# A change to a kernel

A Trainium2 kernel in raw Bass. Each change is traced through the code before it is run; then its result is given, and at the end why.

## The inputs

From the reference program:

~~~python
kernel_name = 'mk_seq_preln_d1_jaxref_r8_e315f4'
~~~

The reference program's inputs, by name, type and shape:

~~~text
L0_attn_x: float32 [1, 2048, 128]
L0_attn_W_in: float32 [576, 128]
L0_attn_dw_weight: float32 [256, 4]
L0_attn_dw_bias: float32 [256]
L0_attn_W_bc: float32 [4096, 256]
L0_attn_W_out: float32 [128, 256]
L0_attn_skip: float32 [256]
L0_attn_A_log: float32 [32, 32]
L0_attn_dt_bias: float32 [32]
L0_ffn_W1: float32 [512, 128]
L0_ffn_b1: float32 [512]
L0_ffn_W2: float32 [128, 512]
L0_ffn_b2: float32 [128]
L0_ffn_scale: float32 []
~~~

## The kernel

This version passes the check below. Parts that the changes do not touch are left out, as marked.

~~~python
from contextlib import ExitStack
import numpy as np
import concourse.bass as bass
from concourse import mybir
F32 = mybir.dt.float32
BF16 = mybir.dt.bfloat16
ALU = mybir.AluOpType
ACT = mybir.ActivationFunctionType
P = 128
T = 2048
DM = 128
DI = 256
NH = 32
NS = 32
DH = DI // NH
KC = 4
FF = 512
L = 32
M = L // 2
TB = 256
NB = T // TB
CH = TB // L
G = NH // 4
GC = G * CH
HG = GC // 2
HU = HG * L
HALO = (KC - 1) * CH
TT = T // P
NQ = 4
U = G * TB
LN_EPS = 1e-5
NORM_EPS = 1e-8
DT_MIN, DT_MAX, K_MAX = 1e-4, 0.1, 0.5
FG = 4
FT = T // FG
def mixer_kernel(nc, a):
    with ExitStack() as ctx:
        def sb(name, shape, dt=F32):
            return ctx.enter_context(nc.sbuf_tensor(name, shape, dt))
        def sem(name):
            return ctx.enter_context(nc.semaphore(name))
# ... lines 42 to 44 left out
        w_conv = sb("w_conv", [P, KC, DI])
# ... lines 46 to 50 left out
        coef = sb("coef", [P, NH * NS])
        a_ch = sb("a_ch", [P, G])
        band = sb("band", [P, 60])
        ident = sb("ident", [P, P])
# ... lines 55 to 61 stand in the diff
        xn_pad = sb("xn_pad", [P, NB, HALO + TB])
        xn_flat = xn_pad[:, :, :].rearrange("p b t -> p (b t)")
        x1_flat = xn_flat[:, 0:T]
        x1 = x1_flat.rearrange("p (i d) -> p i d", d=DM)
# ... lines 66 to 75 left out
        AB = sb("AB", [P, 2, L + 1, GC])
        alpha, bt = AB[:, 0, 0:L], AB[:, 1]
        d_rows_of = bt.rearrange("p l a -> p (l a)").rearrange("p (a l) -> p a l", l=L + 1)
        rec_t = sb("rec_t", [P, 2, 2, 2, HG])
        ZS = sb("ZS", [P, 2, 2, L + 1, GC])
        Z, S = ZS[:, 0], ZS[:, 1]
        to_end = sb("to_end", [P, 2, 2, G, CH + 1])
        across = sb("across", [P, 2, 2, G, CH])
        part = sb("part", [P, 2, 2, G, CH])
        E = sb("E", [P, 2, 2, HU])
        C = sb("C", [P, 2, 2, HU])
        kin = sb("kin", [P, CH, 2, G, DH])
        hist = sb("hist", [P, CH, 2, G, DH])
        kraw = sb("kraw", [P, 2 * CH, 4 * DH])
# ... lines 90 to 94 left out
        SV = sb("SV", [P, 2, TB])
        carry = sb("carry", [P, 2, G, DH])
        ub = sb("ub", [P, GC, L])
        vb = sb("vb", [P, 4, 2, G, 4 * DH])
        VT = E[:, 1, 1, HU // 2:].rearrange("p (a c l) -> p a c l", a=2, l=L)
        raw_flat = raw[:, :, :, :].rearrange("p q h u -> p q (h u)")
# ... lines 101 to 103 left out
        ET = E[:, :, :, :].rearrange("p k h (a l) -> p k (h a) l", l=L)
        GM = [E[:, 0, gh].rearrange("p (a l) -> p a l", l=L) for gh in range(2)]
# ... lines 106 to 114 left out
        ln_stats = sq[:, 0, 0:TT * 6].rearrange("p (i s) -> p i s", s=6)
        xT4 = raw_flat[:, 0]
        xres = raw_flat[:, 2]
        xsplit = [raw_flat[:, 1].bitcast(BF16)[:, T * k:T * k + T] for k in range(2)]
        xsplit.append(raw_flat[:, 3].bitcast(BF16)[:, 0:T])
        xin = E[:, 0].rearrange("p a b -> p (a b)").rearrange("p (i d) -> p i d", d=DM)
# ... lines 121 to 136 stand in the diff
            return psf[:, 1024 * gh:1024 * gh + 1024]
# ... lines 138 to 141 left out
        zeroed = sem("zeroed")
# ... lines 143 to 149 left out
        d_mm = sem("d_mm")
# ... lines 151 to 154 left out
        local_mm = sem("local_mm")
# ... lines 156 to 165 left out
        rec_a = sem("rec_a")
        val_mm = sem("val_mm")
        gate_ready = sem("gate_ready")
        v_ready = sem("v_ready")
        vt_ready = sem("vt_ready")
        w_mm = sem("w_mm")
        sq_ready = sem("sq_ready")
        raw_ready = sem("raw_ready")
        nrm_mm = sem("nrm_mm")
# ... lines 175 to 178 left out
        sv_ready = sem("sv_ready")
# ... lines 180 to 185 left out
        psi_ready = sem("psi_ready")
# ... lines 187 to 189 left out
        gm_ready = sem("gm_ready")
# ... lines 191 to 198 left out
        out_mm = sem("out_mm")
# ... lines 200 to 205 stand in the diff
        copied2 = sem("copied2")
        outer = sem("outer")
        ffn_ready = sem("ffn_ready")
        biased = sem("biased")
        h_mm = sem("h_mm")
        h_ready = sem("h_ready")
        o_mm = sem("o_mm")
        o_step = sem("o_step")
        stored = sem("stored")
        REC = 2 * 2 * M
# ... lines 216 to 218 left out
        OPERAND = (0, 1, 3, 2)
# ... lines 220 to 233 stand in the diff
            w = tile[:, before[0], :, before[1], r] if len(tile.shape) == 5 else tile[:, before[0], before[1], r]
# ... lines 235 to 242 left out
        def _(sp):
# ... lines 244 to 273 left out
            def residual_rows(b):
                sp.wait_ge(x1_ready, b + 1)
                sp.dma_start(xt[:, :, :], xtiles[b]).then_inc(xt_loaded, 16)
# ... lines 277 to 287 left out
            for b in range(1, NB - 1):
                weights(b, 1)
                steps_of(b + 1)
# ... lines 291 to 310 stand in the diff
                pe.wait_ge(raw_ready, 16 * b)
                for half in range(2):
                    for tap in range(KC):
                        mm = pe.matmul(ps[:, bank, TB * half:TB * half + TB], w_conv[:, tap, P * half:P * half + P],
                                       xn_flat[:, CH * tap:][:, bass.ds(b * (HALO + TB), TB)],
                                       start=(tap == 0), stop=(tap == KC - 1))
                mm.then_inc(val_mm, 1)
            def gate(b):
                pe.wait_ge(raw_ready, 16 * b + 16)
                for half in range(2):
                    col = DI + P * half
                    mm = pe.matmul(ps[:, 6, TB * half:TB * half + TB], w_in[:, col:col + P],
                                   xn_flat[:, HALO:][:, bass.ds(b * (HALO + TB), TB)], start=True, stop=True)
                mm.then_inc(gate_mm, 1)
# ... lines 325 to 412 left out
            def chunk_inputs(b, gh):
# ... lines 414 to 419 left out
                for c in range(CH):
                    for comp in range(2):
                        for g4 in range(4):
                            gc = (4 * gh + g4) * CH + c
                            col = 4 * DH * (2 * c + comp)
                            mm = pe.matmul(ps[32 * g4:32 * g4 + 32, 5, col:col + 4 * DH], ET[:, comp, gc, :],
                                           ub[:, gc, :], start=True, stop=True)
                mm.then_inc(k_mm, 1)
            def inputs_moved(b, gh):
                pe.wait_ge(kraw_ready, 2 * b + gh + 1)
                by_group = ps[:, 5, :].rearrange("p (a g d) -> p a g d", g=4, d=DH)
                for r in range(4):
                    for j in range(4):
                        g4 = (j + r) % 4
                        mm = pe.matmul(by_group[32 * j:32 * j + 32, :, g4, :], ident[:, 32 * g4:32 * g4 + 32],
                                       kraw[:, :, DH * j:DH * j + DH], start=True, stop=True)
                mm.then_inc(kin_mm, 1)
            def scores(b, gh, part):
                if part == 0:
# ... lines 439 to 473 stand in the diff
                    for g in range(G):
                        pe.matmul(out_rows(g, c), vb[:, c % 4, 0, g, :], C_rows[:, 0, g, c, :], start=False, stop=False)
                        mm = pe.matmul(out_rows(g, c), vb[:, c % 4, 1, g, :], C_rows[:, 1, g, c, :], start=False,
                                       stop=(c == CH - 1 and g >= 4))
                    mm.then_inc(y_mm, 1)
# ... lines 479 to 489 stand in the diff
                if before:
                    chunk_inputs(b - 1, 1)
# ... lines 492 to 520 left out
            def second_half(b, before, after):
                gate(b)
                if after:
# ... lines 524 to 538 stand in the diff
                inputs_moved(b, 0)
# ... lines 540 to 563 stand in the diff
                pe.transpose(psf[:, DM * i:DM * i + DM], xin[:, i, :], ident[:, :]).then_inc(pro_pe, 1)
            for i in range(TT):
                pe.wait_ge(pro_act, 1 + i // 4 + 1)
                mm = pe.matmul(psf[:, 2048 + 64 * i:2048 + 64 * i + 64],
                               xn_pad[:, i // 2, HALO + P * (i % 2):HALO + P * (i % 2) + P],
                               w_in[:, 2 * DI:], start=True, stop=True)
            mm.then_inc(pro_pe, 1)
            pe.wait_ge(pro, PRO_PAR)
            for i in range(TT):
# ... lines 573 to 595 stand in the diff
            pe.wait_ge(d_out, 1)
            value(0)
# ... lines 598 to 605 left out
            for b in range(1, NB - 1):
                first_half(b, True)
# ... lines 608 to 651 stand in the diff
                act.wait_ge(d_mm, 2 * b + 2 - gh)
                if gh == 1:
                    act.wait_ge(rec_a, REC * b)
                act.activation(d_rows_of[:, HG * gh:HG * gh + HG, 1:].rearrange("p (g c) l -> p g l c", c=CH),
                               over_time(psf[:, 512 * bank:512 * bank + 1024]), ACT.Copy).then_inc(d_out, 1)
            def d_copies(b):
                d_copy(b, 1)
                d_copy(b, 0)
# ... lines 660 to 674 left out
            def value(b, bank=7):
                act.wait_ge(val_mm, b + 1)
                if not isinstance(b, int) or b:
                    act.wait_ge(dtv_used, b)
                    act.wait_ge(sv_ready, 2 * b)
                for half in range(2):
                    act.activation(V[:, half, :], ps[:, bank, TB * half:TB * half + TB], ACT.Silu,
                                   bias=conv_b[:, half:half + 1]).then_inc(v_ready, 1)
            def gate(b):
                act.wait_ge(gate_mm, b + 1)
                act.wait_ge(yg_step, 2 * b)
                act.activation(by_chunk_rows(GS[:, :, :].rearrange("p h t -> p (h t)")), over_time(ps[:, 6, :]),
                               ACT.Silu).then_inc(gate_ready, 1)
            def skipped(b):
                act.wait_ge(v_ready, 2 * b + 2)
                if not isinstance(b, int) or b:
                    act.wait_ge(local_mm, b)
                for half in range(2):
                    act.activation(SV[:, half, :].rearrange("p (c l) -> p l c", l=L),
                                   V[:, half, :].rearrange("p (l c) -> p l c", c=CH), ACT.Copy,
                                   scale=skip[:, half:half + 1]).then_inc(sv_ready, 1)
            def square(b, gh, u):
                act.wait_ge(w_mm, 16 * b + 8 * gh + u + 1)
                if u >= 3:
                    act.wait_ge(nrm_mm, 8 * b + 4 * gh + (u - 3) // 2 + 1)
                elif u == 0 and (not isinstance(b, int) or b or gh):
                    act.wait_ge(nrm_mm, 8 * b + 4 * gh)
                act.activation(sq[:, u % 3, :], ps[:, 6 + u % 2, :], ACT.Square).then_inc(sq_ready, 1)
# ... lines 703 to 730 left out
            def own_values(b):
# ... lines 732 to 734 left out
                for j in range(4):
                    rows = slice(32 * j, 32 * j + 32)
                    act.activation(ub[rows, :, DH * j:DH * j + DH], ps[rows, 2, :].rearrange("p (a d) -> p a d", d=DH),
                                   ACT.Copy).then_inc(ub_ready, 1)
# ... lines 739 to 744 stand in the diff
                act.wait_ge(kin_mm, 2 * b + gh + 1)
                act.wait_ge(st_ready, 18 * b + 1)
                act.activation(kin[:, :, :, 4 * gh:4 * gh + 4, :].rearrange("p c k g d -> p c k (g d)"),
                               ps[:, 5, :].rearrange("p (c k m) -> p c k m", c=CH, k=2), ACT.Copy).then_inc(kin_ready, 1)
            def spread_states(b, c):
# ... lines 750 to 752 left out
                for j in range(4):
                    rows = slice(32 * j, 32 * j + 32)
# ... lines 755 to 760 stand in the diff
                    chunk_inputs(b - 1, 1)
                rows_out(b, 1, 2, 3)
                if before:
                    inputs_moved(b - 1, 1)
                rows_out(b, 1, 3, 4)
# ... lines 766 to 771 stand in the diff
                if not before:
                    act.wait_ge(ub_zero, 1)
                    act.wait_ge(vb_ready, 1)
# ... lines 775 to 797 stand in the diff
                logarithms(b)
# ... lines 799 to 814 left out
# ... lines 815 to 821 stand in the diff
# ... lines 822 to 825 left out
# ... lines 826 to 852 stand in the diff
                ec_of, own = EC * b + EH * gh, EP * b + 4 * gh
                pool.wait_ge(ec, ec_of + 6)
                pool.tensor_tensor(by_chunk_rows(raw[:, 0, gh]), over_time(T0), over_time(E[:, 1, gh]),
                                   ALU.subtract).then_inc(ec_pool, 1)
# ... lines 857 to 936 left out
            for q in range(2):
                for comp in range(2):
                    pool.memset(ZS[:, q, comp, M], 1.0 if q == comp else 0.0).then_inc(zeroed, 1)
            for i in range(2):
                for k in range(2):
# ... lines 942 to 951 stand in the diff
                    split_scales(b, 0)
# ... lines 953 to 964 left out
        def _(dve):
# ... lines 966 to 1027 left out
            def row_scales(b, part):
                n, own = RT * b + 2 * part, rt[0:64, :]
                dve.wait_ge(rt_step, n + 1)
                dve.reciprocal(own, own).then_inc(rt_step, 1)
# ... lines 1032 to 1084 left out
            def turn_b(b, gh):
                for comp in (1, 0):
                    dve.wait_ge(ec_pool, EP * b + 4 * gh + 2 - comp)
# ... lines 1088 to 1094 stand in the diff
                dve.wait_ge(y_mm, 8 * b + 8)
                dve.wait_ge(out_mm, b)
                dve.wait_ge(gate_ready, b + 1)
                dve.tensor_tensor(YG[:, :, :].rearrange("p h t -> p (h t)"), ps[:, 5, :],
                                  GS[:, :, :].rearrange("p h t -> p (h t)"), ALU.mult).then_inc(yg_step, 2)
            def residual(b):
                dve.wait_ge(out_mm, b + 1)
# ... lines 1102 to 1107 stand in the diff
                ins.then_inc(pro, 1)
# ... lines 1109 to 1160 left out
            for half in range(2):
                dve.wait_ge(pro_act, PRO_ACT - 2 + 2 * half)
                cols = slice(T // 2 * half, T // 2 * half + T // 2)
                hi, mid, lo = (xsplit[k][0:NH, cols] for k in range(3))
                link(dve.tensor_copy(hi, xT4[0:NH, cols]))
# ... lines 1166 to 1172 stand in the diff
                    if gh == 0 and before:
                        residual(b - 1)
# ... lines 1175 to 1192 stand in the diff
            block_steps(0, False, True)
# ... lines 1194 to 1247 stand in the diff
           "sel": (P, NH * NS), "band": (P, 60), "ident": (P, P), "causal": (P, L)}
def kernel(**inputs):
# ... lines 1250 to 1256 left out
    def halves(v):
# ... lines 1258 to 1281 left out
    args["x4b"] = nc.dram_tensor("x4b_scratch", (3 * NH, T), BF16, kind="Internal").ap()
# ... lines 1283 to 1286 left out
~~~

## The check

Each version is built for the chip and then run in the instruction-level simulator with its race detector on. The run must end, and the outputs must be finite and agree with the reference within bounds. A version can fail by a data race, a semaphore race, a deadlock, NaN or inf, wrong values, a read of memory that it has not written, or a refusal by the build. The simulator fills memory that was never written with NaN and refuses most reads of bytes that still belong to an earlier tile.

## Change 1, to the kernel above

~~~diff
--- before.py
+++ after.py
@@ -55,7 +55,10 @@
         causal = sb("causal", [P, L])
         one = sb("one", [P, 1])
         guard = sb("guard", [P, 1])
-        junk = sb("junk", [P, 1])
+        junk = sb("junk", [P, 2])
+        ln_guard = sb("ln_guard", [P, 1])
+        ln_off = sb("ln_off", [P, TT])
+        tok_stats = sb("tok_stats", [P, 2, 6])
         a_exp = sb("a_exp", [P, NS])
         ln_mv = sb("ln_mv", [P, TT, 2])
         ln_rstd = sb("ln_rstd", [P, TT])
@@ -121,16 +124,15 @@
         par = C[:, :].rearrange("p a b c -> p (a b c)")[:, 0:TT * 4 * NH].rearrange("p (i k h) -> p i k h", k=4, h=NH)
         tmpf = C[:, :].rearrange("p a b c -> p (a b c)")[:, 2048:4096].rearrange("p (k i h) -> p k i h", k=4, h=NH)
         wv = w_ring[:, :, :].rearrange("p a b -> p (a b)")
-        w1 = wv[:, 0:FF]
-        w2 = wv[:, FF:2 * FF].rearrange("p (b o) -> p b o", b=4)
-        b2b = wv[:, 1024:1152]
-        b1 = wv[:, 1152:1156]
-        scale = wv[:, 1156:1157]
-        lt = wv[:, 1280:1280 + 16 * DM]
-        hT = raw_flat[:, 2:4].rearrange("p k (b t) -> p k b t", b=4)
-        xn2 = ZS[:, 0].rearrange("p k a b -> p (k a b)")[:, 0:T].rearrange("p (i d) -> p i d", d=DM)
-        xn2T = ZS[:, 1].rearrange("p k a b -> p (k a b)")[:, 0:T]
-        yout = C[:, 0].rearrange("p a b -> p (a b)").rearrange("p (i d) -> p i d", d=DM)
+        hT = wv[:, 0:2048].rearrange("p (k b t) -> p k b t", k=2, b=4)
+        w1 = wv[:, 2048:2048 + FF]
+        w2 = wv[:, 2048 + FF:2048 + 2 * FF].rearrange("p (b o) -> p b o", b=4)
+        b2b = wv[:, 3072:3200]
+        b1 = wv[:, 3200:3204]
+        scale = wv[:, 3204:3205]
+        xn2 = wv[:, 3328:4096].rearrange("p (k i d) -> p k i d", k=3, d=DM)
+        xn2T = bt.rearrange("p l a -> p (l a)")
+        lt = (coef, w_conv[:, :, :].rearrange("p k i -> p (k i)"))
         ps = ctx.enter_context(nc.psum_tensor("ps", [P, 8, 512], F32))
         psf = ps[:, :, :].rearrange("p b c -> p (b c)")
         def slot(gh):
@@ -200,6 +202,12 @@
         x1_ready = sem("x1_ready")
         ffn_w = sem("ffn_w")
         lt_moved = sem("lt_moved")
+        ln_sum = sem("ln_sum")
+        ln_var = sem("ln_var")
+        rstd_ready = sem("rstd_ready")
+        rstd_step = sem("rstd_step")
+        norm_act = sem("norm_act")
+        norm_dve = sem("norm_dve")
         ln2 = sem("ln2")
         root2 = sem("root2")
         turned2 = sem("turned2")
@@ -220,14 +228,14 @@
         RT = 4
         UNITS = ((2, 0), (3, 0), (2, 1), (3, 1), (0, 0), (1, 0), (0, 1), (1, 1))
         LAST_USE = (7, 8, 3, 4)
+        UA = NB - 2
+        UE = NB - 3
         FREE = (None, None, 4, 7, 12, 14, EH + 4, EH + 7)
         PRO_XN = 2 * TT + 2 + 1
         PRO_EXP = 2 * TT + 2 + TT + 4 + 3
         PRO_PAR = PRO_EXP + 14
         PRO_SPLIT = PRO_PAR + 8
         PRO_ACT = 1 + 4 + 4 + 4
-        EARLY = TT - 2
-        LN_A = 3 * EARLY + 2
         def two_ways(tile, after, before, r):
             which, at = after
             v = tile[:, which, :, at, r] if len(tile.shape) == 5 else tile[:, which, at, r]
@@ -291,20 +299,24 @@
                 weights(b + 1, 0)
                 residual_rows(b)
             weights(NB - 1, 1)
-            residual_rows(NB - 1)
-            sp.wait_ge(w_mm, 16 * NB)
+            sp.wait_ge(w_mm, 16 * NB - 8 + max(LAST_USE[2:]))
             sp.dma_start(w1, a["w1"]).then_inc(ffn_w, 16)
             sp.dma_start(w2, a["w2"]).then_inc(ffn_w, 16)
             sp.dma_start(b2b, a["b2"].partition_broadcast(P)).then_inc(ffn_w, 16)
             sp.dma_start(b1, a["b1"]).then_inc(ffn_w, 16)
             sp.dma_start(scale, a["scale"].partition_broadcast(P)).then_inc(ffn_w, 16)
-            sp.wait_ge(ln2, 2 * EARLY + 3)
-            sp.dma_start(lt[0:1, :].rearrange("o (t d) -> o t d", d=DM), xn2[1:17, 0, :]).then_inc(lt_moved, 16)
+            sp.wait_ge(d_mm, 2 * NB)
+            sp.wait_ge(val_mm, NB)
+            sp.wait_ge(norm_act, 1)
+            for i in range(2):
+                sp.dma_start(lt[i][0:1, :].rearrange("o (t d) -> o t d", d=DM),
+                             xn2[1 + 8 * i:9 + 8 * i, 0, 0, :]).then_inc(lt_moved, 16)
+            residual_rows(NB - 1)
             yd = a["y"].rearrange("(i p) d -> p i d", p=P)
-            for f in range(FG):
-                sp.wait_ge(o_step, 2 * (f + 1))
-                sp.dma_start(yd[:, 4 * f:4 * f + 4, :], yout[:, 4 * f:4 * f + 4, :]).then_inc(stored, 16)
-            sp.wait_ge(stored, 16 * FG)
+            for u in range(NB):
+                sp.wait_ge(o_step, u + 1)
+                sp.dma_start(yd[:, 2 * u:2 * u + 2, :], x1[:, 2 * u:2 * u + 2, :]).then_inc(stored, 16)
+            sp.wait_ge(stored, 16 * NB)
         @block.tensor
         def _(pe):
             def value(b, bank=7):
@@ -439,35 +451,37 @@
                     pe.wait_ge(ec, EC * b + EH * gh + EH)
                     pe.wait_ge(ec_pool, EP * b + 4 * gh + 4)
                     pe.wait_ge(kin_ready, 2 * b + gh + 1)
-                    if gh == 1 and isinstance(b, int) and b + 1 == NB:
-                        pe.wait_ge(gate_ready, NB)
-                    elif gh == 1:
+                    if gh == 1 and b + 1 < NB:
                         pe.wait_ge(coef_used, 10 * b + 20)
                 elif part == 2 and gh == 0:
                     pe.wait_ge(gm_ready, 3 * b + 1)
                 pe.sem_inc(begun, 1)
                 for k in range(8 * part, 8 * part + 8):
-                    last = isinstance(b, int) and b + 1 == NB
-                    gc, bank = HG * gh + k, 5 if gh == 0 else 6 * last + k // 16
+                    gc, bank = HG * gh + k, 5 if gh == 0 else k // 16
                     for comp in range(2):
                         for j in range(4):
                             rows = slice(32 * j, 32 * j + 32)
                             mm = pe.matmul(ps[rows, bank, L * (k % 16):L * (k % 16) + L], EF[comp][rows, gc, :],
                                            C_rows[rows, comp, gc // CH, gc % CH, :], start=(comp == 0), stop=(comp == 1))
-                if part == 3 or (part == 1 and gh == 0):
+                if part == 3 or (part == 1 and (gh == 0 or b + 1 == NB)):
                     mm.then_inc(g_mm, 1)
             def out_rows(g, c):
                 return ps[32 * (g % 4):32 * (g % 4) + 32, 5, (g // 4) * TB + c * L:(g // 4) * TB + c * L + L]
-            def outputs_local(b):
-                pe.wait_ge(gm_ready, 3 * b + 3)
-                pe.wait_ge(sv_ready, 2 * b + 2)
-                for half in range(2):
-                    pe.matmul(ps[:, 5, TB * half:TB * half + TB], ident[:, :], SV[:, half, :], start=(half == 0), stop=False)
+            def outputs_local(b, halves=(0, 1)):
+                if 0 in halves:
+                    pe.wait_ge(sv_ready, 2 * b + 2)
+                    pe.wait_ge(gm_ready, 3 * b + 2)
+                    for half in range(2):
+                        pe.matmul(ps[:, 5, TB * half:TB * half + TB], ident[:, :], SV[:, half, :], start=(half == 0), stop=False)
+                if 1 in halves:
+                    pe.wait_ge(gm_ready, 3 * b + (3 if b + 1 < NB else 4))
                 for c in range(CH):
-                    for g in range(G):
-                        gc = g * CH + c
-                        mm = pe.matmul(out_rows(g, c), ub[:, gc, :], GM[gc // HG][:, gc % HG, :], start=False, stop=False)
-                mm.then_inc(local_mm, 1)
+                    for gh in halves:
+                        for g in range(4 * gh, 4 * gh + 4):
+                            gc = g * CH + c
+                            mm = pe.matmul(out_rows(g, c), ub[:, gc, :], GM[gh][:, gc % HG, :], start=False, stop=False)
+                if 1 in halves:
+                    mm.then_inc(local_mm, 1)
             def outputs_state(b, first):
                 pe.wait_ge(vb_ready, 8 * b + first + 5)
                 for c in range(first, first + 4):
@@ -479,11 +493,62 @@
             def projection(b):
                 pe.wait_ge(root, 2 * b + 4 if not isinstance(b, int) or b + 1 < NB else 2 * NB)
                 pe.wait_ge(yg_step, 2 * b + 2)
+                if b + 1 == NB:
+                    pe.wait_ge(copied2, NB - 1)
                 for i in range(2):
                     for half in range(2):
                         mm = pe.matmul(ps[:, 4, DM * i:DM * i + DM], YG[:, half, P * i:P * i + P], w_out[:, half, :],
                                        start=(half == 0), stop=(half == 1))
                 mm.then_inc(out_mm, 1)
+            def outer_products():
+                def token(t):
+                    i = (t - 1) % 8
+                    return lt[(t - 1) // 8][0:1, DM * i:DM * i + DM]
+                pe.wait_ge(lt_moved, 32)
+                pe.wait_ge(raw_ready, 16 * NB)
+                for r in range(4):
+                    pe.matmul(ps[:, 7, DM * r:DM * r + DM], token(2 + 2 * r), token(1 + 2 * r), start=True, stop=True)
+                pe.wait_ge(gate_ready, NB)
+                for r in range(4):
+                    out = ps[:, 6, :].rearrange("p (q o) -> p q o", q=4)[:, :, 32 * r:32 * r + 32]
+                    mm = pe.matmul(out, token(10 + 2 * r), token(9 + 2 * r).rearrange("o (k q) -> o q k", q=4),
+                                   start=True, stop=True)
+                mm.then_inc(outer, 1)
+            def turn_tokens(u):
+                pe.wait_ge(x1_ready, NB if u + 1 < NB else NB + 1)
+                if u:
+                    pe.wait_ge(copied2, u)
+                if u < UA:
+                    pe.wait_ge(norm_act, 2 * u + 2)
+                else:
+                    pe.wait_ge(norm_dve, 2 * (u - UA) + 2)
+                for i in range(2):
+                    mm = pe.transpose(ps[:, 4, DM * i:DM * i + DM], xn2[:, u % 3, i, :], ident[:, :])
+                mm.then_inc(turned2, 1)
+            def hidden(u):
+                pe.wait_ge(copied2, u + 1)
+                if u == 0:
+                    pe.wait_ge(ffn_ready, 2)
+                for hb in range(4):
+                    if u:
+                        pe.wait_ge(h_ready, 4 * u - 3 + hb)
+                    pe.matmul(ps[:, 6 + hb // 2, TB * (hb % 2):TB * (hb % 2) + TB], w1[:, P * hb:P * hb + P],
+                              xn2T[:, TB * u:TB * u + TB], start=True, stop=True).then_inc(h_mm, 1)
+            def back(u):
+                if u == 0:
+                    pe.wait_ge(ffn_w, 80)
+                else:
+                    pe.wait_ge(o_step, u)
+                out = ps[:, 4, TB:2 * TB]
+                pe.matmul(out, ident[:, :], x1_flat[:, TB * u:TB * u + TB], start=True, stop=False)
+                pe.matmul(out.rearrange("p (i d) -> p i d", d=DM), ident[:, :],
+                          b2b.unsqueeze(1).broadcast_to([P, 2, DM]), start=False, stop=False)
+                for hb in range(4):
+                    pe.wait_ge(h_ready, 4 * u + hb + 1)
+                    for i in range(2):
+                        mm = pe.matmul(out[:, DM * i:DM * i + DM], hT[:, u % 2, hb, P * i:P * i + P],
+                                       w2[:, hb, :], start=False, stop=(hb == 3))
+                mm.then_inc(o_mm, 1)
             def first_half(b, before):
                 product(b, 1, 0)
                 product(b, 1, 1)
@@ -524,15 +589,14 @@
                     value(b + 1)
                 if before:
                     projection(b - 1)
-                if after:
-                    d_rows(b + 1, 1)
+                if not after:
+                    return last_half(b)
+                d_rows(b + 1, 1)
                 scale(b, 2)
-                if after:
-                    d_rows(b + 1, 0)
+                d_rows(b + 1, 0)
                 scale(b, 3)
-                if after:
-                    product(b + 1, 0, 0)
-                    product(b + 1, 0, 1)
+                product(b + 1, 0, 0)
+                product(b + 1, 0, 1)
                 scale(b, 4)
                 chunk_inputs(b, 0)
                 scale(b, 5)
@@ -540,24 +604,69 @@
                 scores(b, 0, 0)
                 scores(b, 0, 1)
                 scale(b, 6)
-                if after:
-                    product(b + 1, 0, 2)
-                    sums(b + 1, 0, 0)
+                product(b + 1, 0, 2)
+                sums(b + 1, 0, 0)
                 scores(b, 0, 2)
                 scale(b, 7)
-                if after:
-                    product(b + 1, 0, 3)
+                product(b + 1, 0, 3)
                 scores(b, 0, 3)
-                if after:
-                    product(b + 1, 0, 4)
-                    sums(b + 1, 0, 1)
-                if after:
-                    product(b + 1, 0, 5)
-                    dt_rows(b + 1)
-                    product(b + 1, 0, 6)
-                    sums(b + 1, 0, 2)
-                    product(b + 1, 0, 7)
-                    sums(b + 1, 0, 3)
+                product(b + 1, 0, 4)
+                sums(b + 1, 0, 1)
+                product(b + 1, 0, 5)
+                dt_rows(b + 1)
+                product(b + 1, 0, 6)
+                sums(b + 1, 0, 2)
+                product(b + 1, 0, 7)
+                sums(b + 1, 0, 3)
+            def last_half(b):
+                outer_products()
+                scale(b, 2)
+                turn_tokens(0)
+                scale(b, 3)
+                hidden(0)
+                turn_tokens(1)
+                back(0)
+                scale(b, 4)
+                hidden(1)
+                chunk_inputs(b, 0)
+                scale(b, 5)
+                inputs_moved(b, 0)
+                turn_tokens(2)
+                scores(b, 0, 0)
+                back(1)
+                scores(b, 0, 1)
+                scale(b, 6)
+                hidden(2)
+                turn_tokens(3)
+                back(2)
+                scale(b, 7)
+                scores(b, 0, 2)
+                hidden(3)
+                scores(b, 0, 3)
+                turn_tokens(4)
+                back(3)
+                hidden(4)
+                back(4)
+                chunk_inputs(b, 1)
+                turn_tokens(5)
+                inputs_moved(b, 1)
+                scores(b, 1, 0)
+                hidden(5)
+                scores(b, 1, 1)
+                back(5)
+                turn_tokens(6)
+                scores(b, 1, 2)
+                outputs_local(b, (0,))
+                hidden(6)
+                scores(b, 1, 3)
+                back(6)
+                outputs_local(b, (1,))
+                outputs_state(b, 0)
+                outputs_state(b, 4)
+                projection(b)
+                turn_tokens(NB - 1)
+                hidden(NB - 1)
+                back(NB - 1)
             pe.wait_ge(head_loaded, 16 * NHEAD)
             for i in range(TT):
                 pe.wait_ge(pro, PRO_XN + i)
@@ -573,23 +682,7 @@
                 mm = pe.transpose(psf[:, P * i:P * i + P], par[:, i].rearrange("p k h -> p (k h)"), ident[:, :])
             mm.then_inc(pro_pe, 1)
             pe.wait_ge(pro_act, PRO_ACT)
-            def turn_tiles(i0, i1):
-                for i in range(i0, i1):
-                    pe.wait_ge(ln2, (2 * EARLY + 3 + i) if i < EARLY else (LN_A + 7 + i - EARLY))
-                    pe.transpose(psf[:, DM * i:DM * i + DM], xn2[:, i, :], ident[:, :]).then_inc(turned2, 1)
-            def outer_products():
-                pe.wait_ge(lt_moved, 16)
-                pe.wait_ge(gm_ready, 3 * NB)
-                def token(t):
-                    return lt[0:1, (t - 1) * DM:t * DM]
-                for r in range(4):
-                    pe.matmul(ps[:, 6, DM * r:DM * r + DM], token(2 + 2 * r), token(1 + 2 * r), start=True, stop=True)
-                for r in range(4):
-                    out = ps[:, 7, :].rearrange("p (q o) -> p q o", q=4)[:, :, 32 * r:32 * r + 32]
-                    mm = pe.matmul(out, token(10 + 2 * r), token(9 + 2 * r).rearrange("o (k q) -> o q k", q=4),
-                                   start=True, stop=True)
-                mm.then_inc(outer, 1)
-            pe.wait_ge(zeroed, 15)
+            pe.wait_ge(zeroed, 16)
             pe.wait_ge(w_loaded, 16 * NREST)
             d_rows(0, 1)
             d_rows(0, 0, 4)
@@ -608,44 +701,6 @@
                 second_half(b, True, True)
             first_half(NB - 1, True)
             second_half(NB - 1, True, False)
-            last = NB - 1
-            chunk_inputs(last, 1)
-            inputs_moved(last, 1)
-            for part in range(4):
-                scores(last, 1, part)
-            turn_tiles(0, EARLY)
-            outputs_local(last)
-            outputs_state(last, 0)
-            outer_products()
-            outputs_state(last, 4)
-            projection(last)
-            def hidden(f):
-                for hb in range(4):
-                    pe.wait_ge(copied2, f + 1)
-                    pe.wait_ge(ffn_ready, 2)
-                    k = 4 * f + hb
-                    if k >= 2:
-                        pe.wait_ge(h_ready, k - 1)
-                    pe.matmul(ps[:, 6 + k % 2, :], w1[:, P * hb:P * hb + P], xn2T[:, FT * f:FT * f + FT],
-                              start=True, stop=True).then_inc(h_mm, 1)
-            def back(f):
-                pe.wait_ge(h_ready, 4 * f + 4)
-                if f == 0:
-                    pe.wait_ge(x1_ready, NB + 1)
-                if f >= 2:
-                    pe.wait_ge(o_step, 2 * f - 3)
-                for i in range(4):
-                    for hb in range(4):
-                        mm = pe.matmul(ps[:, 4 + f % 2, DM * i:DM * i + DM], hT[:, f % 2, hb, P * i:P * i + P],
-                                       w2[:, hb, :], start=(hb == 0), stop=(hb == 3))
-                mm.then_inc(o_mm, 1)
-            hidden(0)
-            for f in range(FG):
-                if f == 1:
-                    turn_tiles(EARLY, TT)
-                if f + 1 < FG:
-                    hidden(f + 1)
-                back(f)
         @block.scalar
         def _(act):
             def d_copy(b, gh, bank=6):
@@ -739,6 +794,8 @@
             def chunk_inputs(b, gh):
                 act.wait_ge(k_mm, 2 * b + gh + 1)
                 act.wait_ge(kin_mm, 2 * b + gh)
+                if b >= 2:
+                    act.wait_ge(ln_var, 2 * b - 2)
                 act.activation(kraw[:, :, :], ps[:, 5, :].rearrange("p (a m) -> p a m", m=4 * DH),
                                ACT.Copy).then_inc(kraw_ready, 1)
             def inputs_moved(b, gh):
@@ -755,6 +812,46 @@
                     act.activation(vb[rows, :, :, :, DH * j:DH * j + DH].rearrange("p c k g d -> p (c k g) d"),
                                    hist[rows, c:c + 4].rearrange("p c k g d -> p (c k g) d"),
                                    ACT.Copy).then_inc(vb_ready, 1)
+            def token_stats(u):
+                act.wait_ge(x1_ready, u + 2)
+                for i in range(2):
+                    t = 2 * u + i
+                    act.activation(kraw[:, 4 * i:4 * i + 4, :].rearrange("p a m -> p (a m)"), x1[:, t, :], ACT.Identity,
+                                   scale=-1.0 / DM, accum_out=ln_mv[:, t, 0:1]).then_inc(ln_sum, 1)
+                for i in range(2):
+                    t = 2 * u + i
+                    act.wait_ge(ln_sum, t + 1)
+                    act.activation(kraw[:, 8 + 4 * i:12 + 4 * i, :].rearrange("p a m -> p (a m)"), x1[:, t, :], ACT.Square,
+                                   bias=ln_mv[:, t, 0:1], accum_out=ln_mv[:, t, 1:2]).then_inc(ln_var, 1)
+            def token_roots():
+                act.wait_ge(ln_var, 2 * UA)
+                act.activation(ln_rstd[:, 0:2 * UA], ln_mv[:, 0:2 * UA, 1], ACT.Sqrt, bias=ln_guard[:, :],
+                               scale=1.0 / DM).then_inc(root2, 1)
+            def normed(u, i0=0):
+                act.wait_ge(rstd_ready, 1)
+                if u == 0:
+                    act.wait_ge(w_mm, 16 * NB - 8 + max(LAST_USE[2:]))
+                elif u >= 3:
+                    act.wait_ge(lt_moved, 32)
+                    act.wait_ge(turned2, u - 2)
+                for i in range(i0, 2 if u or i0 else 1):
+                    t = 2 * u + i
+                    act.activation(xn2[:, u % 3, i, :], x1[:, t, :], ACT.Identity, bias=ln_off[:, t:t + 1],
+                                   scale=ln_rstd[:, t:t + 1]).then_inc(norm_act, 1)
+            def tokens_turned(u):
+                act.wait_ge(turned2, u + 1)
+                act.wait_ge(rec_a, REC * NB)
+                act.activation(xn2T[:, TB * u:TB * u + TB], ps[:, 4, 0:TB], ACT.Copy).then_inc(copied2, 1)
+            def gelu(u):
+                for hb in range(4):
+                    act.wait_ge(h_mm, 4 * u + hb + 1)
+                    if u >= 2:
+                        act.wait_ge(o_mm, u - 1)
+                    act.activation(hT[:, u % 2, hb, :], ps[:, 6 + hb // 2, TB * (hb % 2):TB * (hb % 2) + TB], ACT.Gelu,
+                                   bias=b1[:, hb:hb + 1]).then_inc(h_ready, 1)
+            def tokens_out(u):
+                act.wait_ge(o_mm, u + 1)
+                act.activation(x1_flat[:, TB * u:TB * u + TB], ps[:, 4, TB:2 * TB], ACT.Copy).then_inc(o_step, 1)
             def first_half(b, before):
                 rows_out(b, 1, 0, 2)
                 if before:
@@ -766,6 +863,11 @@
                 if before:
                     spread_states(b - 1, 0)
                 rows_out(b, 1, 4, 7)
+                if b >= 2:
+                    token_stats(b - 2)
+                if b + 1 == NB:
+                    token_roots()
+                    normed(0)
                 if before:
                     spread_states(b - 1, 4)
                 rows_out(b, 1, 7, 8)
@@ -775,23 +877,59 @@
                 split_scales(b, 0)
                 own_values(b)
                 roots(b, 1)
-            def second_half(b, after):
+            def second_half(b):
                 skipped(b)
                 gate(b)
-                if after:
-                    value(b + 1)
-                    d_copies(b + 1)
+                value(b + 1)
+                d_copies(b + 1)
                 split_scales(b, 1)
-                if after:
-                    square(b + 1, 0, 0)
-                    square(b + 1, 0, 1)
+                square(b + 1, 0, 0)
+                square(b + 1, 0, 1)
                 chunk_inputs(b, 0)
                 inputs_moved(b, 0)
-                if after:
-                    copy_out(b + 1, 0, 0)
-                    copy_out(b + 1, 0, 1)
-                if after:
-                    next_block(b + 1)
+                copy_out(b + 1, 0, 0)
+                copy_out(b + 1, 0, 1)
+                next_block(b + 1)
+            def last_half(b):
+                skipped(b)
+                gate(b)
+                normed(0, 1)
+                normed(1)
+                tokens_turned(0)
+                split_scales(b, 1)
+                gelu(0)
+                normed(2)
+                tokens_turned(1)
+                tokens_out(0)
+                gelu(1)
+                chunk_inputs(b, 0)
+                inputs_moved(b, 0)
+                tokens_turned(2)
+                tokens_out(1)
+                gelu(2)
+                normed(3)
+                tokens_turned(3)
+                tokens_out(2)
+                gelu(3)
+                normed(4)
+                tokens_turned(4)
+                tokens_out(3)
+                gelu(4)
+                normed(5)
+                tokens_out(4)
+                chunk_inputs(b, 1)
+                inputs_moved(b, 1)
+                act.wait_ge(ln2, 5)
+                act.activation(ln_rstd[:, 2 * UA:2 * UA + 2], ln_mv[:, 2 * UA:2 * UA + 2, 1], ACT.Sqrt).then_inc(root2, 1)
+                gelu(5)
+                spread_states(b, 0)
+                gelu(6)
+                spread_states(b, 4)
+                act.activation(junk[:, 0:1], ln_guard[:, :], ACT.Sqrt)
+                act.wait_ge(ln2, 11)
+                act.activation(ln_rstd[:, 2 * UA + 2:], ln_mv[:, 2 * UA + 2:, 1], ACT.Sqrt).then_inc(root2, 1)
+                act.activation(junk[:, 1:2], ln_guard[:, :], ACT.Gelu)
+                gelu(NB - 1)
             def next_block(b):
                 products_turned(b)
                 rows_out(b, 0, 2, 3)
@@ -815,7 +953,7 @@
             act.wait_ge(pro_pe, TT + 2)
             for k in range(4):
                 act.activation(xT4[:, 512 * k:512 * k + 512], ps[:, k, :], ACT.Copy).then_inc(pro_act, 1)
-            act.wait_ge(zeroed, 15)
+            act.wait_ge(zeroed, 16)
             d_copy(0, 1)
             d_copy(0, 0, 4)
             value(0)
@@ -826,27 +964,12 @@
             rows_out(0, 0, 0, 8)
             roots(0, 0)
             first_half(0, False)
-            second_half(0, True)
+            second_half(0)
             for b in range(1, NB - 1):
                 first_half(b, True)
-                second_half(b, True)
+                second_half(b)
             first_half(NB - 1, True)
-            second_half(NB - 1, False)
-            chunk_inputs(NB - 1, 1)
-            inputs_moved(NB - 1, 1)
-            act.wait_ge(ln2, 2 * EARLY + 1)
-            act.activation(ln_rstd[:, 0:EARLY], ln_mv[:, 0:EARLY, 1], ACT.Sqrt).then_inc(root2, 1)
-            spread_states(NB - 1, 0)
-            spread_states(NB - 1, 4)
-            act.wait_ge(ln2, LN_A + 5)
-            act.activation(ln_rstd[:, EARLY:], ln_mv[:, EARLY:, 1], ACT.Sqrt).then_inc(root2, 1)
-            for k in range(4 * FG):
-                f, hb = k // 4, k % 4
-                act.wait_ge(h_mm, k + 1)
-                if hb == 0 and f >= 2:
-                    act.wait_ge(o_mm, f - 1)
-                act.activation(hT[:, f % 2, hb, :], ps[:, 6 + k % 2, :], ACT.Gelu,
-                               bias=b1[:, hb:hb + 1]).then_inc(h_ready, 1)
+            last_half(NB - 1)
         @block.gpsimd
         def _(pool):
             def sheared(b, gh):
@@ -942,10 +1065,11 @@
                     pool.memset(to_end[:, i, k, :, 0:1], 1.0 if i == k else 0.0).then_inc(zeroed, 1)
             pool.memset(one[:, :], 1.0).then_inc(zeroed, 1)
             pool.memset(guard[:, :], NORM_EPS).then_inc(zeroed, 1)
+            pool.memset(ln_guard[:, :], LN_EPS).then_inc(zeroed, 1)
             pool.wait_ge(pro_act, 1 + 4)
             pool.tensor_copy(halo[:, :, :, 1:], ends[:, :, :, 0:CH - 1]).then_inc(zeroed, 1)
             pool.tensor_copy(halo[:, 1:, :, 0], ends[:, 0:NB - 1, :, CH - 1]).then_inc(zeroed, 1)
-            pool.wait_ge(zeroed, 15)
+            pool.wait_ge(zeroed, 16)
             pool.wait_ge(pro_act, PRO_ACT)
             def operand_sums(b):
                 if not isinstance(b, int) or b:
@@ -1088,7 +1212,12 @@
                     dve.transpose(E[:, comp, gh], raw[:, 1 - comp, gh]).then_inc(et_ready, 1)
             def mask_scores(b, part):
                 dve.wait_ge(g_mm, 3 * b + part + 1)
-                gm, scored = (GM[0][:, 16 * part:16 * part + 16], ps[:, 5, :]) if part < 2 else (GM[1], psf[:, 3072:4096] if isinstance(b, int) and b + 1 == NB else slot(0))
+                if part < 2:
+                    gm, scored = GM[0][:, 16 * part:16 * part + 16], ps[:, 5, :]
+                elif b + 1 < NB:
+                    gm, scored = GM[1], slot(0)
+                else:
+                    gm, scored = GM[1][:, 16 * (part - 2):16 * (part - 2) + 16], ps[:, part - 2, :]
                 dve.tensor_tensor(gm, scored.rearrange("p (a l) -> p a l", l=L),
                                   causal[:, :].unsqueeze(1).broadcast_to([P, gm.shape[1], L]), ALU.mult).then_inc(gm_ready, 1)
             def gated(b):
@@ -1102,6 +1231,47 @@
                 dve.wait_ge(xt_loaded, 16 * b + 16)
                 dve.tensor_tensor(x1_flat[:, bass.ts(b, TB)], ps[:, 4, 0:TB], xt[:, :, :].rearrange("p i d -> p (i d)"),
                                   ALU.add).then_inc(x1_ready, 1)
+            def token_scales():
+                m = slice(0, 2 * UA)
+                dve.wait_ge(root2, 1)
+                dve.reciprocal(ln_rstd[:, m], ln_rstd[:, m]).then_inc(rstd_step, 1)
+                dve.wait_ge(rstd_step, 1)
+                dve.wait_ge(ln_sum, 2 * UA)
+                dve.tensor_tensor(ln_off[:, m], ln_mv[:, m, 0], ln_rstd[:, m], ALU.mult).then_inc(rstd_ready, 1)
+            def mixed_weights():
+                dve.wait_ge(outer, 1)
+                dve.wait_ge(ffn_w, 80)
+                dve.scalar_tensor_tensor(out=w1, in0=ps[:, 7, :], scalar=scale, in1=w1, op0=ALU.mult,
+                                         op1=ALU.add).then_inc(ffn_ready, 1)
+                dve.scalar_tensor_tensor(out=w2, in0=ps[:, 6, :].rearrange("p (b o) -> p b o", b=4), scalar=scale,
+                                         in1=w2, op0=ALU.mult, op1=ALU.add).then_inc(ffn_ready, 1)
+            def unit_stats(u):
+                n = 6 * (u - UA)
+                dve.wait_ge(x1_ready, u + 2)
+                for i in range(2):
+                    dve.bn_stats(tok_stats[:, i, :], x1[:, 2 * u + i, :]).then_inc(ln2, 1)
+                for i in range(2):
+                    dve.wait_ge(ln2, n + i + 1)
+                    dve.bn_aggr(ln_mv[:, 2 * u + i, :], tok_stats[:, i, :]).then_inc(ln2, 1)
+                dve.wait_ge(ln2, n + 4)
+                v = ln_mv[:, 2 * u:2 * u + 2, 1]
+                dve.tensor_scalar(v, v, LN_EPS, None, ALU.add).then_inc(ln2, 1)
+            def unit_normed(u):
+                m = slice(2 * u, 2 * u + 2)
+                dve.wait_ge(root2, u - UA + 2)
+                dve.reciprocal(ln_rstd[:, m], ln_rstd[:, m]).then_inc(ln2, 1)
+                dve.wait_ge(ln2, 6 * (u - UA) + 6)
+                dve.wait_ge(turned2, u - 2)
+                for i in range(2):
+                    t = 2 * u + i
+                    dve.tensor_scalar(xn2[:, u % 3, i, :], x1[:, t, :], ln_mv[:, t, 0:1], ln_rstd[:, t:t + 1],
+                                      ALU.subtract, ALU.mult).then_inc(norm_dve, 1)
+            def tokens_turned(u):
+                dve.wait_ge(turned2, u + 1)
+                dve.tensor_copy(xn2T[:, TB * u:TB * u + TB], ps[:, 4, 0:TB]).then_inc(copied2, 1)
+            def tokens_out(u):
+                dve.wait_ge(o_mm, u + 1)
+                dve.tensor_copy(x1_flat[:, TB * u:TB * u + TB], ps[:, 4, TB:2 * TB]).then_inc(o_step, 1)
             count = [0]
             def link(ins):
                 count[0] += 1
@@ -1166,7 +1336,7 @@
                 link(dve.tensor_tensor(xres[0:NH, cols], xT4[0:NH, cols], hi, ALU.subtract))
                 link(dve.tensor_copy(mid, xres[0:NH, cols]))
                 link(dve.tensor_tensor(lo, xres[0:NH, cols], mid, ALU.subtract))
-            dve.wait_ge(zeroed, 15)
+            dve.wait_ge(zeroed, 16)
             dve.sem_inc(x1_ready, 1)
             def block_steps(b, before, after):
                 def after_e(gh):
@@ -1175,18 +1345,27 @@
                     elif gh == 1:
                         if after:
                             running_products(b + 1)
+                            mask_scores(b, 0)
+                def after_t(gh):
+                    if gh == 0:
+                        row_scales(b, 1)
+                        if not after:
+                            mixed_weights()
+                    elif not after:
                         mask_scores(b, 0)
                 hooks = {2: lambda b: row_scales(b, 0), 5: turn_values} if before else {11: lambda b: row_scales(b, 0), 12: lambda b: split_first(), 13: turn_values}
                 if before:
                     hooks[8] = lambda b: mask_scores(b - 1, 2)
                     hooks[15] = lambda b: gated(b - 1)
+                if not after:
+                    hooks[12] = lambda b: token_scales()
                 coefficients(b, before)
                 recursion(b, hooks)
                 dve.wait_ge(rec_a, REC * b + REC)
                 if after:
                     dve.memset(d_rows_of[:, :, 0], 0.0).then_inc(zero_col, 1)
-                operands(b, 0, after_e=lambda: after_e(0), after_t=lambda: row_scales(b, 1), after_scale=lambda: turn_b(b, 0))
-                operands(b, 1, after_e=lambda: after_e(1), after_scale=lambda: mask_scores(b, 1))
+                operands(b, 0, after_e=lambda: after_e(0), after_t=lambda: after_t(0), after_scale=lambda: turn_b(b, 0))
+                operands(b, 1, after_e=lambda: after_e(1), after_t=lambda: after_t(1), after_scale=lambda: mask_scores(b, 1))
                 turn_b(b, 1)
             dve.wait_ge(w_loaded, 16 * NREST)
             running_products(0)
@@ -1194,54 +1373,21 @@
             for b in range(1, NB - 1):
                 block_steps(b, True, True)
             block_steps(NB - 1, True, False)
-            def layernorm(i0, i1, n, part):
-                m = i1 - i0
-                for i in range(i0, i1):
-                    dve.bn_stats(ln_stats[:, i, :], x1[:, i, :]).then_inc(ln2, 1)
-                for i in range(i0, i1):
-                    dve.wait_ge(ln2, n + i - i0 + 1)
-                    dve.bn_aggr(ln_mv[:, i, :], ln_stats[:, i, :]).then_inc(ln2, 1)
-                dve.wait_ge(ln2, n + 2 * m)
-                dve.tensor_scalar(ln_mv[:, i0:i1, 1], ln_mv[:, i0:i1, 1], LN_EPS, None, ALU.add).then_inc(ln2, 1)
-                dve.wait_ge(root2, part + 1)
-                dve.reciprocal(ln_rstd[:, i0:i1], ln_rstd[:, i0:i1]).then_inc(ln2, 1)
-                dve.wait_ge(ln2, n + 2 * m + 2)
-                for i in range(i0, i1):
-                    dve.tensor_scalar(xn2[:, i, :], x1[:, i, :], ln_mv[:, i, 0:1], ln_rstd[:, i:i + 1],
-                                      ALU.subtract, ALU.mult).then_inc(ln2, 1)
-            def bias(i0, i1):
-                dve.wait_ge(ffn_w, 16 * 5)
-                dve.wait_ge(ln2, LN_A if i0 == 0 else LN_A + 8)
-                dve.tensor_tensor(x1[:, i0:i1], x1[:, i0:i1], b2b.unsqueeze(1).broadcast_to([P, i1 - i0, DM]),
-                                  ALU.add).then_inc(biased, 1)
-            def copy_turned(f):
-                dve.wait_ge(turned2, 4 * f + 4)
-                dve.tensor_copy(xn2T[:, 512 * f:512 * f + 512], ps[:, f, :]).then_inc(copied2, 1)
-            dve.wait_ge(nrm_mm, 8 * NB)
-            dve.wait_ge(psi_ready, 10 * NB)
-            dve.wait_ge(x1_ready, NB)
-            layernorm(0, EARLY, 0, 0)
-            mask_scores(NB - 1, 2)
-            copy_turned(0)
-            dve.wait_ge(outer, 1)
-            dve.scalar_tensor_tensor(out=w1, in0=ps[:, 6, :], scalar=scale, in1=w1, op0=ALU.mult,
-                                     op1=ALU.add).then_inc(ffn_ready, 1)
-            dve.scalar_tensor_tensor(out=w2, in0=ps[:, 7, :].rearrange("p (b o) -> p b o", b=4), scalar=scale,
-                                     in1=w2, op0=ALU.mult, op1=ALU.add).then_inc(ffn_ready, 1)
-            gated(NB - 1)
-            copy_turned(1)
-            copy_turned(2)
-            residual(NB - 1)
-            dve.wait_ge(x1_ready, NB + 1)
-            layernorm(EARLY, TT, LN_A, 1)
-            copy_turned(FG - 1)
-            bias(0, EARLY)
-            bias(EARLY, TT)
-            dve.wait_ge(biased, 2)
-            for f in range(FG):
-                dve.wait_ge(o_mm, f + 1)
-                dve.tensor_tensor(yout[:, 4 * f:4 * f + 4, :], ps[:, 4 + f % 2, :].rearrange("p (i d) -> p i d", d=DM),
-                                  x1[:, 4 * f:4 * f + 4, :], ALU.add).then_inc(o_step, 2)
+            last = NB - 1
+            unit_stats(last - 1)
+            unit_normed(last - 1)
+            tokens_turned(5)
+            mask_scores(last, 2)
+            tokens_out(5)
+            tokens_turned(6)
+            mask_scores(last, 3)
+            tokens_out(6)
+            gated(last)
+            residual(last)
+            unit_stats(last)
+            unit_normed(last)
+            tokens_turned(last)
+            tokens_out(last)
 _SHAPES = {"x": (T, DM), "w_in": (DM, 2 * DI + 2 * NH), "w_bc": (2 * NQ, P, 8 * P), "w_out": (P, 2, DM),
            "conv_w": (KC * DI,), "conv_b": (P, 2), "skip": (P, 2), "dt_bias": (NH,), "A_log": (NH, NS), "A_ch": (P, G),
            "w1": (DM, FF), "w2": (P, 4, DM), "b1": (P, 4), "b2": (DM,), "scale": (1,),
~~~

### Trace

1. The hunks, in the diff's order.
- Buffers: `junk` widens to 2; `ln_guard`, `ln_off`, `tok_stats` are new.
- Views: `hT` and `xn2` move into `wv`, and `w1`, `w2`, `b2b`, `b1`, `scale` move within it. `xn2T` moves to `bt`, `lt` to `coef` and `w_conv`, and `y` is stored from `x1`.
- Semaphores: `ln_sum`, `ln_var`, `rstd_ready`, `rstd_step`, `norm_act`, `norm_dve`.
- SP: feed-forward loads move earlier, there are two `lt` DMAs, a later `residual_rows(NB-1)`, and 8 stores.
- PE: last-block scores use banks 0 and 1, `outputs_local` splits, and a `last_half` interleaves feed-forward units over banks 4, 6 and 7.
- ACT: `token_stats`, `normed`, `gelu`, `tokens_out`.
- Pool: one more memset, so `zeroed` is 16.
- DVE: masks split, `token_scales`, `mixed_weights`, and two units of layernorm.

2. Sizes. `hT` covers `wv` 0..2047, w1 2048..2559, w2 2560..3071, b2b 3072..3199, b1 3200..3203, scale 3204, and xn2 3328..4095 (3·2·128 = 768). None overlap. `bt` has 33·64 = 2112 columns against 2048 needed. `coef` holds 32·32 = 1024 and `w_conv` 4·256 = 1024, each exactly 8 tokens of 128. SBUF growth is about 120 bytes per partition.

3. Could the ring still feed products? With NB = 8, SP waits `w_mm` 128-8+4 = 124. `LAST_USE` for slots 2 and 3 is 3 and 4, so both are finished; `normed(0)` has the same wait. `gelu(0)` writes slots 0 and 1. ACT has by then issued `square(7,1,7)`, which waits `w_mm` 128. Closed.

4. Are `coef`, `w_conv` and `bt` free? SP waits `d_mm` 16 and `val_mm` 8 before the `lt` DMAs. The readers of `coef` are left out, so only the wait is visible. `tokens_turned` on ACT waits `rec_a` REC·8. DVE's turn of unit 5 follows `recursion(7)` and `dve.wait_ge(rec_a, REC * b + REC)`.

5. Statistics. ACT sums `-x/DM` into `ln_mv[...,0]`, giving -mean. `Square` with that bias sums to 128·var. `Sqrt` with scale 1/128 and bias 1e-5 gives the deviation. The reciprocal, then `ln_off` = -mean·rstd, make `x*rstd+off` the layernorm. `ln_guard` is set before ACT's `wait_ge(zeroed, 16)`. Units 0..5 run at b = 2..7, so `ln_var` reaches 12 = 2·UA. Scratch `kraw`: `token_stats(b-2)` follows ACT's `inputs_moved(b-1,1)`, whose `kin_mm` wait means PE has read `kraw`. The next `chunk_inputs(b,0)` waits `ln_var` 2b-2, exactly the count after unit b-2. For b = 7 that is 12.

6. Slot rotation of `xn2`. `normed(0)` yields t=0 alone (`norm_act` 1), `normed(0,1)` t=1 (2), `normed(1)` 4, and `normed(5)` 12. Unit 3 reuses slot 0 after `lt_moved` 32 and `turned2` 1; unit 5 waits `turned2` 3. DVE unit 6 waits `turned2` 4 and unit 7 waits 5. Each is the transpose of u-3.

7. Does the early part deadlock? `normed(0)` needs `rstd_ready` from DVE hook 12, which needs `root2` 1 from ACT just before it. Hook 15 needs `spread_states(6,4)`, after `normed(0)` on ACT, and 15 follows 12. `mixed_weights` waits `outer`. PE issues that before scale 2 and needs `gate_ready` 8, whose `yg_step` 14 comes from hook 15, already passed. `turn_tokens(0)` needs `x1_ready` 8 from `residual(6)` in `after_e(0)`, and PE's `projection(6)` comes earlier. ACT's `split_scales(7,1)` follows `tokens_turned(0)`, which asks PE only for scale 2 and the transpose. The exact wait of `scale` is left out; the `FREE` table gives no printed cycle.

8. The middle units. For u=2, hidden waits `copied2` 3 and `h_ready` 5..8. Gelu waits `o_mm` 1 before reusing `hT[0]`, and back waits `o_step` 2. ACT's order gelu(1), chunk_inputs(0), inputs_moved(0), tokens_turned(2), tokens_out(1), gelu(2) matches PE's hidden(1), chunk_inputs, inputs_moved, turn(2), back(1), hidden(2).

9. The end. `g_mm` is 21 before block 7, then 22, 23, 24, 25. Masks wait 22..25 and `gm_ready` ends at 25. `outputs_local(7,(0,))` waits 23, so both masks of bank 5 have been read, and the second half waits 25. DVE runs turned(5), mask 2, out(5), turned(6), mask 3, out(6), gated. PE runs hidden(5), scores 1, back(5), turn(6), scores 2, hidden(6), scores 3, back(6), with no crossing. `ln2` reads 5, 6, then 11, 12, agreeing with ACT. `projection(7)` waits `copied2` 7, `turn_tokens(7)` waits `x1_ready` 9, and `xt_loaded` reaches 128 after SP saw `x1_ready` 8.

10. Can two engines muddle `o_step` or `copied2`? ACT raises counts 1..5 and DVE 6..8. `back(u)` waits `o_step` u, so back(5) waits for ACT's fifth before DVE can run out(5). `turn_tokens(u)` waits `copied2` u likewise. Single order.

11. Accumulation in bank 4. `back` opens columns 256..511 with `start=True`, and its later matmuls have no transpose between them in PE order. The Trainium skill's PSUM page says a `first_mm` clears a whole bank × quadrant; here it falls only between closed groups. `projection` closes each 128 columns before the next start. In bank 5 `outputs_local` starts half 0, then half 1. The second start clears bits of half 0, yet `start=(half == 0)` makes only the first matmul a start. The second overwrites on clear bits, and later adds land on set bits.

12. Same bank, other columns. Is PE's `hidden` hb=1 (bank 6, 256..511) ordered against `gelu` hb=0 reading bank 6, 0..255? Gelu waits `h_mm` 1 and PE continues, so nothing orders them. Likewise `back(0)` on bank 4 runs beside ACT's `tokens_turned(1)`. The PSUM page says such overlap raises a collision on the chip even at disjoint columns. No byte is shared: each rewritten column range is held by `h_ready` 4u-3+hb, `copied2` u or `o_step` u, and at the first and last units also by `ffn_ready` 2 or `x1_ready`. This stays the open risk, dependent on whether the check works by bank or by bytes.

13. Weighing. Counts, slots and queue orders agree to the last unit, and values follow the reference algebra. The riskiest access is the half-bank sharing of step 12. At the level of bytes it is closed by `pe.wait_ge(h_ready, 4 * u - 3 + hb)`; at the level of banks it would be a conflict. The forecast is a pass, with the bank conflict the main alternative.

Verdict before the run: it passes the check (chance of passing: 60 in 100).

### Result

The version failed with a data race.

~~~text
PsumBankConflict: PSUM bank conflict (core 0): Activation READ(ps) and the earlier PE WRITE(ps) both use PSUM bank 6, partitions 0-31, and nothing orders them: the earlier instruction is PE instruction #7638 and engine Activation is only synchronized with PE instructions through #7637.
Prior Instruction I-8640 :  PE Matmult out=[dt.float32@ps_set+3328:[[4096, 128], [1, 256]]] in=[dt.float32@AB_set+2112:[[4224, 128], [1, 256]], dt.float32@w_ring_set+2176:[[4096, 128], [1, 128]]] start_tensor_calc=True stop_tensor_calc=True tile_size=(128, 128) tile_position=(0, 0)  update:S[h_mm]++1
Current Instruction I-10990 : ACT Activation wait:S[h_mm]>=1 out=[dt.float32@w_ring_set:[[4096, 128], [1, 256]]] in=[dt.float32@ps_set+3072:[[4096, 128], [1, 256]], dt.float32@w_ring_set+3200:[[4096, 128], [1, 1]], 1, 0] func=ActivationFunctionType.Gelu  update:S[h_ready]++1
~~~

## Trying a fix

Step 12's open risk is the fault. PE #7638 is `hidden(0)`, hb=1, writing bank 6 from column 256; Activation's `gelu(0)`, hb=0, waits only `h_mm` 1, hence #7637. Bank 7 and bank 4's transpose and output halves slip alike; each needs bank-wide hand-over.

~~~diff
--- before.py
+++ after.py
@@ -496,4 +496,5 @@
                 if b + 1 == NB:
                     pe.wait_ge(copied2, NB - 1)
+                    pe.wait_ge(o_step, NB - 1)
                 for i in range(2):
                     for half in range(2):
@@ -519,4 +520,6 @@
                 if u:
                     pe.wait_ge(copied2, u)
+                if u >= 2:
+                    pe.wait_ge(o_step, u - 1 if u < 5 else u)
                 if u < UA:
                     pe.wait_ge(norm_act, 2 * u + 2)
@@ -532,5 +535,5 @@
                 for hb in range(4):
                     if u:
-                        pe.wait_ge(h_ready, 4 * u - 3 + hb)
+                        pe.wait_ge(h_ready, 4 * u - 2 + 2 * (hb // 2))
                     pe.matmul(ps[:, 6 + hb // 2, TB * (hb % 2):TB * (hb % 2) + TB], w1[:, P * hb:P * hb + P],
                               xn2T[:, TB * u:TB * u + TB], start=True, stop=True).then_inc(h_mm, 1)
@@ -540,4 +543,6 @@
                 else:
                     pe.wait_ge(o_step, u)
+                if u < 4:
+                    pe.wait_ge(copied2, u + 2)
                 out = ps[:, 4, TB:2 * TB]
                 pe.matmul(out, ident[:, :], x1_flat[:, TB * u:TB * u + TB], start=True, stop=False)
@@ -845,5 +850,5 @@
             def gelu(u):
                 for hb in range(4):
-                    act.wait_ge(h_mm, 4 * u + hb + 1)
+                    act.wait_ge(h_mm, 4 * u + 2 * (hb // 2) + 2)
                     if u >= 2:
                         act.wait_ge(o_mm, u - 1)
~~~

`gelu` now starts after both matmuls of its bank, and PE rewrites that bank after both reads. In bank 4 each transpose, projection and `back` waits for every earlier read; units 0 to 3 need `copied2` u+2, whose transpose PE has already issued. Following both queues shows no cycle. The new risk is a wait in left-out lines, or a conflict in another bank that the first one hid. Chance of passing: 74 in 100.

The patched version stopped with an error in the simulator.

~~~text
RuntimeError: I-8663: start=False matmul into ps outside an open accumulation group in that PSUM bank (none started, already stopped, or the data belongs to another group): missing start=True?
~~~

### A second try, on top of the first

The bank 6 conflict no longer shows, and a fault hidden behind it does: a matmul with `start=False` finds no open group in its bank. In `back`, the identity matmul starts one group over 256 columns of bank 4 and the bias matmul joins it. At hb=3 the matmul for i=0 carries `stop=(hb == 3)` and ends the group; the next, i=1, still has `start=False`. Counting one number per printed wait and matmul from I-8640, I-8663 is likely exactly that i=1 matmul of `back(0)`. Change 1 set this off by joining the two column halves under one start. A repair can close the group once on each quadrant, on the last matmul there, as `outputs_state` does with `c == CH - 1 and g >= 4`. A second start would clear the bank's bits and lose nothing finished, but it would drop the residual and bias partial sum.

~~~diff
--- before.py
+++ after.py
@@ -553,5 +553,5 @@
                     for i in range(2):
                         mm = pe.matmul(out[:, DM * i:DM * i + DM], hT[:, u % 2, hb, P * i:P * i + P],
-                                       w2[:, hb, :], start=False, stop=(hb == 3))
+                                       w2[:, hb, :], start=False, stop=(hb == 3 and i == 1))
                 mm.then_inc(o_mm, 1)
             def first_half(b, before):
~~~

The group in bank 4 now stays open through all eight weight matmuls and closes on the one that raises `o_mm`, so no reader sees an open group. No transpose or projection falls inside it on PE. Counts and sizes are unchanged. What remains is a fault later in the last block, in bank 5's split group or in the waits added before, since the run had reached only the first `back`. Chance of passing: 75 in 100.

The patched version passed the check.

The run confirms that the bank order and the single stop together pass; no chip ran them. The patch cures both faults, giving up gelu beside its bank's second matmul, `back` beside `tokens_turned` and, at units 5 and 6, the transpose beside `tokens_out(4)` and `tokens_out(5)`. The `h_ready` edit and projection's `o_step` wait repeat existing order and were not tested alone. "it would drop the residual and bias partial sum" falls short: a start at hb=3, i=1 also drops that half's products for hb 0 to 2.

## Why change 1 failed

The deciding rule is per bank × quadrant, not per byte: the PSUM page of the Trainium skill gives it, and the first message applies it. Before change 1 each hidden matmul filled a whole bank, `ps[:, 6 + k % 2, :]`. Gelu's wait for `k + 1` therefore covered the bank's only writer, and PE's wait for `h_ready` `k - 1` covered its last reader. Outputs used banks 4 and 5, with transposes turned elsewhere.

On a chip, accesses that overlap in time can raise `PSUM_COLLISION`, end with status 1004 and return wrong reads, at disjoint columns too.

The second fault has another rule. In this kernel the simulator requires every `start=False` matmul to fall inside an open group of its bank, and a stop ends that group on the quadrants it writes, whichever columns it names. Before the change each `i` had its own group, opened at hb=0 and closed at hb=3. Under one start for both halves, only the last matmul may stop. The same page says that `last_mm` has no observable effect on trn2, so the early stop alone would not change the sums there.

The trace in hindsight. Step 12 found the reported pair. Step 13 went wrong by making the verdict hang on bytes versus banks and then forecasting a pass, although the page cited in step 12 already says that accesses at disjoint columns collide.

Step 12's `h_ready` 4u-3+hb holds only a column range: at u=1, hb=0 it is 1, which leaves gelu hb=1 of bank 6 unawaited. The bank is safe on that side because `back(0)` comes before `hidden(1)` on PE and waits `h_ready` 4.

Step 12's second place, `back(0)` beside ACT's `tokens_turned(1)` in bank 4, is the same fault by the printed code; no run reported it. The patched version orders it with `copied2` u+2 in `back` for u below 4, and orders `tokens_out` before the next transpose with `o_step`.

Step 11 looked at where `back` starts its group and not at where it stops. With `stop=(hb == 3)` inside `for i in range(2)`, the i=0 matmul ends the group one matmul too early. Step 11 also speaks of a second start in `outputs_local` that clears bits of half 0; with `start=(half == 0)` there is no second start, and the one start clears the bits of both halves.

Recounting steps 3, 5, 6, 9 and 10 gives the same counts. Step 3 is loose in one place: `gelu(0)` fills only `hT[:, 0]`, columns 0..1023 of `wv`, and `gelu(1)` fills the next 1024.

To carry over. When a change packs two PSUM results of separate semaphore counts into one 2 KiB bank on the same 32-partition quadrant, check that every access there by one engine is ordered, before or after, against every access by another; disjoint columns order nothing. Where the results share one start, check that in each quadrant only the last matmul stops the group.
